# A change to a kernel

A Trainium2 kernel in raw Bass. Each change is traced through the code before it is run; then its result is given, and at the end why.

## The inputs

From the reference program:

~~~python
kernel_name = 'mk_gnn_preln_d4_gnn_r8_d6eeb2'
~~~

The reference program's inputs, by name, type and shape:

~~~text
x: float32 [1250, 512]
src: int32 [21250]
dst: int32 [21250]
edge_attr_128: float32 [21250, 128]
edge_weight: float32 [21250]
edge_weight1: float32 [21250, 1]
L0_gnn_W_self: float32 [512, 512]
L0_gnn_W_neigh: float32 [512, 512]
L0_gnn_bias: float32 [512]
L0_gnn_gamma: float32 [512]
L0_gnn_beta: float32 [512]
L1_gnn_W1: float32 [512, 256]
L1_gnn_b1: float32 [256]
L1_gnn_W2: float32 [256, 512]
L1_gnn_b2: float32 [512]
L2_gnn_W1: float32 [512, 640]
L2_gnn_b1: float32 [512]
L2_gnn_W2: float32 [512, 512]
L2_gnn_b2: float32 [512]
L2_gnn_W_ih: float32 [1536, 512]
L2_gnn_W_hh: float32 [1536, 512]
L2_gnn_b_ih: float32 [1536]
L2_gnn_b_hh: float32 [1536]
L2_gnn_gamma: float32 [512]
L2_gnn_beta: float32 [512]
L2_gnn_run_mean: float32 [512]
L2_gnn_run_var: float32 [512]
L3_gnn_W: float32 [512, 512]
L3_gnn_b: float32 [512]
~~~

## The kernel

This version passes the check below. Parts that the changes do not touch are left out, as marked.

~~~python
from contextlib import ExitStack
from itertools import islice
import concourse.bass as bass
from concourse import mybir
ACT = mybir.ActivationFunctionType
ALU = mybir.AluOpType
AX = mybir.AxisListType
F32 = mybir.dt.float32
F32R = mybir.dt.float32r
BF16 = mybir.dt.bfloat16
I32 = mybir.dt.int32
N = 1250
E = 21250
D = 512
HID = 256
NB = 10
ROW = 17
TR = 7
TE = TR * ROW
NW = 313
GW = [125, 125, 73]
GN = [125, 125, 63]
LB = 125
LT = 18
LCAP = LT * 128
# ... lines 26 to 32 stand in the diff
    def wait(self, *after):
        for t in after:
            if t is None:
                continue
            if isinstance(t, list):
                self.wait(*t)
                continue
            sem, value = t
            if self.seen.get(sem.name, 0) < value:
                self.seen[sem.name] = value
                self.ops.append(lambda e, sem=sem, value=value: e.wait_ge(sem, value))
    def do(self, fn, *after):
        self.wait(*after)
        self.n += 1
        self.ops.append(lambda e: fn(e).then_inc(self.sem, 1))
        return (self.sem, self.n)
    def quiet(self, fn, *after):
        self.wait(*after)
        self.ops.append(fn)
    def last(self):
        return (self.sem, self.n)
    def flag(self, cell, *after):
        self.wait(*after)
        def fn(e):
            self.reg = e.alloc_register("flag_" + self.sem.name)
            e.reg_load(self.reg, cell)
        self.ops.append(fn)
    def note(self):
        self.n += 1
        self.ops.append(lambda e: e.sem_inc(self.sem, 1))
        return (self.sem, self.n)
    def branch(self, fn):
        def op(e):
            with e.If_ne(self.reg, 0):
                fn(e)
        self.ops.append(op)
    def run(self, e):
        for op in self.ops:
            op(e)
class Slot:
    def __init__(self, sem):
        self.sem, self.n = sem, 0
    def load(self, eng, out, in_, *after):
        eng.wait(*after)
        self.n += 16
        eng.ops.append(lambda e: e.dma_start(out, in_).then_inc(self.sem, 16))
        return (self.sem, self.n)
def rows(b):
    return 128 if b < NB - 1 else N - 128 * (NB - 1)
def got(e, sem, n):
    e.wait_ge(sem, n)
    e.sem_inc(sem, -n)
def chain_ops(e, sem, *fns):
    for fn in fns:
        fn(e).then_inc(sem, 1)
        got(e, sem, 1)
def weave(*gens):
    gens = list(gens)
    while gens:
        for g in list(gens):
            if next(g, gens) is gens:
                gens.remove(g)
def seq(*gens):
    for g in gens:
        yield from g
def gnn(nc, io, out):
    ctx = ExitStack()
    sem = lambda name: ctx.enter_context(nc.semaphore(name))
    BASE = 16512
    def sb(name, shape, dt, off):
        return nc.alloc_sbuf_tensor_at(name, shape, dt, offset=BASE + off)
    slots = {}
    def slot(name):
        if name not in slots:
            slots[name] = Slot(sem("d_" + name))
        return slots[name]
    pe, act, dve, pool, sp = (Engine(sem(n)) for n in ("s_pe", "s_act", "s_dve", "s_pool", "s_sp"))
    off = 0
    def const(name, shape, dt):
        nonlocal off
# ... lines 113 to 130 left out
    OC = const("oc", [128, 320], BF16)
    RC = const("rc", [128, 320], BF16)
    P_WP = off
    WP = const("wp", [128, 6, 320], BF16)
# ... lines 135 to 169 left out
    P_Y = P_HI + 51200
# ... lines 171 to 184 left out
    TMP = [sb(f"tmp{i}", [128, 3, TE], F32, P_Y + 5760 + 1440 * i) for i in range(6)]
    TPI = [sb(f"tpi{i}", [128, 3, TE], I32, P_Y + 14400 + 1440 * i) for i in range(2)]
    WR = sb("wr", [128, 2, 128], F32, P_Y + 17280)
# ... lines 188 to 195 left out
    TWF = [sb(f"twf{i}", [128, 2, TE], F32, P_W1 + 3520 + 960 * i) for i in range(2)]
# ... lines 197 to 248 left out
    GW_ = [[[sb(f"gw{i}{p}{mat}", [128, 4, 384], F32R, at + 6144 * ((0, 1), (3, 2))[p][mat]) for mat in range(2)] for p in range(2)] for i, at in enumerate((P_W, P_HI + 20480))]
# ... lines 250 to 267 left out
        pool.do(lambda e, t=t: e.memset(t[:, :, :], 1.0))
    c_nh = pool.do(lambda e: e.memset(NHALF[:, :], -0.5))
    for t in (ONE_B, ONE_F, DR):
        pool.do(lambda e, t=t: e.memset(t[:, :], 1.0))
# ... lines 272 to 298 left out
    act.quiet(lambda e: e.activation(WARM[:, :], NHALF[:1, :1], ACT.Copy), c_nh)
# ... lines 300 to 310 left out
    def row_starts():
# ... lines 312 to 316 left out
        t_cmp.append(t)
# ... lines 318 to 335 left out
    def wsplit(m, k):
        t_wh[m][k] = act.do(lambda e: e.activation(WSN[m][0][:, k, :], WRAW[m][:, k, :], ACT.Copy), l_w[m][k])
        t_wl[m][k] = dve.do(lambda e: e.tensor_tensor(WSN[m][1][:, k, :], WRAW[m][:, k, :], WSN[m][0][:, k, :].bitcast(F32), ALU.subtract), t_wh[m][k])
# ... lines 339 to 351 left out
    def ht_hi(l, b, ps, hi, *after):
        n = rows(b)
        src = ps.rearrange("p (k n) -> p k n", k=4)[:, :, :n]
        t_hth[l, b] = act.do(lambda e: e.activation(hi[:, :, :n], src, ACT.Copy), t_tr[l, b], *after)
    def ht_lo(l, b, ps, hi, lo, *after):
        n = rows(b)
        src = ps.rearrange("p (k n) -> p k n", k=4)[:, :, :n]
        t_htl[l, b] = dve.do(lambda e: e.tensor_tensor(lo[:, :, :n], src, hi[:, :, :n].bitcast(F32), ALU.subtract), t_hth[l, b], *after)
    def sg(b, m):
        n = rows(b)
        ps = bank(2 + 2 * m + b % 2)[:n, :]
# ... lines 363 to 372 left out
    def g_hi(b):
        n = rows(b)
        t_gh[b] = act.do(lambda e: e.activation(G[0][:n, b, :], bank(4 + b % 2)[:n, :], ACT.Copy), t_sg[b])
# ... lines 376 to 379 left out
    def g_lo(b):
        n = rows(b)
        t_gl[b] = dve.do(lambda e: e.tensor_tensor(G[1][:n, b, :], bank(4 + b % 2)[:n, :], G[0][:n, b, :].bitcast(F32), ALU.subtract), t_gh[b])
# ... lines 383 to 402 left out
    trans(0, 1, bank(1))
    for g0, g1, n in ((0, 2, 125), (2, 3, GN[2])):
        t_idx = dve.do(lambda e, g0=g0, g1=g1, n=n: e.tensor_scalar(IDX[:n, g0:g1], bank(6)[:n, g0:g1], float(N - TR), 2.0 * ROW, ALU.min, ALU.mult), t_cnt)
    t_offs = dve.do(lambda e: e.tensor_scalar(OFFF[:, :], bank(6)[:1, 8:18], float(ROW), float(E - LCAP), ALU.mult, ALU.min), t_cnt)
    t_offs = dve.do(lambda e: e.tensor_copy(OFFS[:, :], OFFF[:, :]), t_offs)
    l_gi = [None] * 3
    l_gf = [None] * 3
    for g in range(3):
        for t, src, lst, name in ((GI, io["ei"], l_gi, "gi"), (GF, io["ef"], l_gf, "gf")):
            s = slot(f"{name}{g}")
            pool.wait(t_idx)
            s.n += 16
            pool.ops.append(lambda e, g=g, t=t, src=src, s=s: e.indirect_dma_start(
                t[:GN[g], g, :, :].rearrange("p j c -> p (j c)"), None, src.rearrange("r a (c o) -> (r a c) o", o=1),
                bass.IndirectOffsetOnAxis(ap=IDX[:GN[g], g:g + 1], axis=0)).then_inc(s.sem, 16))
            lst[g] = (s.sem, s.n)
    sp.wait(t_offs)
    s_mi = slot("mi")
    for b in range(NB):
        h, r = divmod(b, 5)
        s_mi.n += 32
        def fn(e, b=b, h=h, r=r):
            v = e.value_load(OFFS[0:1, b:b + 1], min_val=0, max_val=E - LCAP)
            for a in range(2):
                e.dma_start(MI[LT * r:LT * (r + 1), h, a, :], io["sd"][a:a + 1, bass.ds(v, LCAP)].rearrange("a (j p) -> (a j) p", p=128)).then_inc(s_mi.sem, 16)
        sp.ops.append(fn)
    l_mi = (s_mi.sem, s_mi.n)
    t_codes = {}
    t_ct = {}
    t_cd = []
    t_pre = {}
    def codes(g):
        n = GN[g]
        src = GI[:n, g, :, 0:ROW]
        dst = GI[:n, g, :, ROW:2 * ROW]
        v = lambda t: t[:n, g, :].rearrange("p (j c) -> p j c", c=ROW)
        dl, u, m, q4, rc, oc = TMP
        qi, pi = TPI
        tw = TWF[g % 2]
        w = [act.do(lambda e, a=a: e.activation(tw[:n, a, :].rearrange("p (j c) -> p j c", c=ROW), GF[:n, g, :, ROW * a:ROW * (a + 1)], ACT.Copy),
                    l_gf[g], t_ct.get(g - 2), t_codes.get(g - 2)) for a in range(2)]
        a = dve.do(lambda e: e.tensor_scalar(v(dl), dst, WCOL[:n, g:g + 1], -1.5, ALU.subtract, ALU.add), l_gi[g], c_io)
        yield
        b = dve.do(lambda e: e.tensor_scalar(v(qi), src, 7, 2, ALU.logical_shift_right, ALU.logical_shift_left))
        yield
        c = dve.do(lambda e: e.tensor_scalar(v(pi), src, 127, None, ALU.bitwise_and))
        yield
        f = dve.do(lambda e: e.tensor_tensor(v(u), v(dl), v(dl), ALU.mult), a)
        yield
        b = dve.do(lambda e: e.tensor_copy(v(q4), v(qi)), b)
        yield
        c = dve.do(lambda e: e.tensor_copy(v(oc), v(pi)), c)
        yield
        b = dve.do(lambda e: e.tensor_tensor(v(rc), v(dl), v(q4), ALU.add), b)
        yield
        d = dve.do(lambda e: e.tensor_scalar(v(m), v(u), 4.0, 1024.0, ALU.is_gt, ALU.mult), f)
        yield
        d = dve.do(lambda e: e.scalar_tensor_tensor(v(rc), v(rc), 1.5, v(m), ALU.add, ALU.add), b, d)
        yield
        f = dve.do(lambda e: e.tensor_scalar(u[:n, g, :], u[:n, g, :], 4.0, 0.0, ALU.is_lt, ALU.add, accum_out=CNT[:n, g:g + 1]), d, c_ms)
        yield
        for x in range(4):
            f = dve.do(lambda e, x=x: e.tensor_scalar(m[:n, g, :], dl[:n, g, :], x - 1.5, 0.0, ALU.is_equal, ALU.add, accum_out=CDEG[:n, g, 0, x:x + 1]), f, d)
            yield
            f = dve.do(lambda e, x=x: e.tensor_tensor_reduce(q4[:n, g, :], m[:n, g, :], tw[:n, 0, :], 1.0, 0.0, ALU.mult, ALU.add, accum_out=CDEG[:n, g, 1, x:x + 1]), f, w)
            yield
        t_cd.append(f)
        t_codes[g] = [f]
        t_pre[g] = [c, d, w]
    def codes_trans(g):
        n = GN[g]
        oc, rc, tw, ps = TMP[5], TMP[4], TWF[g % 2], bank(6 + g % 2)
        free = [t_cnt, t_offs, t_idx] if g == 0 else ([] if g == 1 else t_codes[0])
        for k, t in enumerate((oc[:n, g, :], rc[:n, g, :], tw[:n, 0, :], tw[:n, 1, :])):
            fn = lambda e, k=k, t=t: e.transpose(ps[:TE, 128 * k:128 * k + n], t, IDENT[:n, :n])
            if k < 3:
                pe.quiet(fn, t_pre[g], c_id, free)
            else:
                t_ct[g] = pe.do(fn)
    def codes_evac(g):
# ... lines 483 to 495 stand in the diff
        yield
        y = dve.do(lambda e: e.tensor_tensor(WP[:TE, 4:6, cols], WR[:TE, :, :n], WP[:TE, 2:4, cols], ALU.subtract), y)
        yield
        t_codes[g].append(y)
    t_c2 = {}
    def codes2():
        t_c2["m"] = dve.do(lambda e: e.tensor_copy(MF[:90, :, :, :], MI[:90, :, :, :]), l_mi)
        yield
    def codes2_trans():
        a = t_c2["m"]
        for a2 in range(2):
            for h in range(2):
                fn = lambda e, a2=a2, h=h: e.transpose(bank(7)[:, 256 * a2 + 90 * h:256 * a2 + 90 * h + 90], MF[:90, h, a2, :], IDENT[:90, :90])
                if (a2, h) == (1, 1):
                    t_c2["t"] = pe.do(fn, a, t_codes[1])
                else:
                    pe.quiet(fn, a, t_codes[1])
    def codes2_evac():
        ps = bank(7)
        x = dve.do(lambda e: e.tensor_copy(SIDX[:, :], ps[:, 0:180]), t_c2["t"])
        yield
        y = dve.do(lambda e: e.tensor_tensor(DLF[:, :], ps[:, 256:436], TBASE[:, :], ALU.subtract), t_c2["t"], c_io)
        yield
        z = dve.do(lambda e: e.tensor_copy(SDL[:, :], DLF[:, :]), y)
        yield
        u = dve.do(lambda e: e.tensor_tensor(DLF[:, :], DLF[:, :], DLF[:, :], ALU.mult), z)
        yield
        u = dve.do(lambda e: e.tensor_scalar(DLF[:, :], DLF[:, :], 62.5 * 62.5, 0.0, ALU.is_lt, ALU.add, accum_out=CNT[:, 3:4]), u)
        yield
        t_c2["c"] = [u, x, y, z]
    def flag():
        c = dve.do(lambda e: e.tensor_reduce(CNT[:, 4:5], CNT[:, 0:3], AX.X, ALU.add), t_codes[2], c_ms)
        p = pe.do(lambda e: e.matmul(bank(7)[:1, 500:502], ONE_F[:, :], CNT[:, 3:5], start=True, stop=True), t_c2["c"], c)
        yield
        f = dve.do(lambda e: e.tensor_scalar(CNT[0:1, 5:7], bank(7)[:1, 500:502], float(E), None, ALU.not_equal), p)
        yield
        f = dve.do(lambda e: e.tensor_tensor(CNT[0:1, 7:8], CNT[0:1, 5:6], CNT[0:1, 6:7], ALU.max), f)
        yield
        t_c2["flag"] = dve.do(lambda e: e.tensor_copy(FLAG[:, :], CNT[0:1, 7:8]), f)
        yield
    degd = nc.dram_tensor("deg_scratch", [2, 128 * NB], F32).ap()
    t_deg = {}
    def degrees():
        for g in range(3):
            l = slot("degd").load(sp, degd[:, 0:4 * NW].rearrange("m (w l) -> w m l", l=4)[125 * g:125 * g + GN[g]], CDEG[:GN[g], g, :, :], t_cd)
        for m in range(2):
            slot("deg").load(sp, DR[NB * m:NB * m + 9, :], degd[m, 0:1152].rearrange("(b p) -> b p", p=128), l, c_ms)
            t_deg["l"] = slot("deg").load(sp, DR[NB * m + 9:NB * m + 10, 0:N - 1152], degd[m:m + 1, 1152:N])
    def degrees_evac():
        t = pe.do(lambda e: e.transpose(bank(0)[:, 0:2 * NB], DR[:, :], IDENT[:2 * NB, :2 * NB]), t_deg["l"], t_hth[0, 8], t_htl[0, 8])
        t_deg["l"] = dve.do(lambda e: e.tensor_copy(DEG[:, :, :], bank(0)[:, 0:2 * NB].rearrange("p (m b) -> p m b", m=2)), t)
        yield
    def dinv1():
        c, w = DEG[:, 0, :], DEG[:, 1, :]
        t = dve.do(lambda e: e.tensor_scalar(RDEG[:, :], c, 1.0, None, ALU.max), t_deg["l"])
        yield
        a = dve.do(lambda e: e.tensor_scalar(w, w, 1.0, None, ALU.add), t_deg["l"])
        yield
        t_deg["r"] = dve.do(lambda e: e.reciprocal(RDEG[:, :], RDEG[:, :]), t)
        yield
        m = dve.do(lambda e: e.tensor_scalar(DMASK[:, :], w, 0.0, None, ALU.is_gt), a)
        yield
        a = dve.do(lambda e: e.tensor_tensor(DTMP[:, :], w, DMASK[:, :], ALU.mult), m)
        yield
        a = dve.do(lambda e: e.tensor_tensor(DTMP[:, :], DTMP[:, :], DMASK[:, :], ALU.subtract), a)
        yield
        a = dve.do(lambda e: e.tensor_scalar(DTMP[:, :], DTMP[:, :], 1.0, None, ALU.add), a)
        yield
        t_deg["p"] = rsqrt(DTMP[:, :], DINV[:, :], a)
    def dinv2():
        t_deg["d"] = dve.do(lambda e: e.tensor_tensor(DINV[:, :], DINV[:, :], DMASK[:, :], ALU.mult), t_deg["p"])
        yield
        yield
    def batch(i, k):
        w0 = 32 * i + 4 * k
        return w0 // 4, w0, min(4, NW - w0)
    NK = [8] * (NB - 1) + [7]
    quarters = [[(i, k) for k in (2 * q, 2 * q + 1) if k < NK[i]] for i in range(NB) for q in range(4)]
    t_oh = {}
    t_build = {}
    def onehots(i, k):
# ... lines 577 to 580 left out
        need = t_codes[min(2, (w0 + nw - 1) // 125)]
        a = dve.do(lambda e: e.tensor_tensor(r[:TE, :, 0, :nw], IO_R[:TE, :, :nw], RC[:TE, sl].unsqueeze(1).to_broadcast([TE, 40, nw]), ALU.is_equal), free, need, c_io)
        yield
        b = dve.do(lambda e: e.tensor_tensor(o[:TE, :, :nw], IO_O[:TE, :, :nw], OC[:TE, sl].unsqueeze(1).to_broadcast([TE, 128, nw]), ALU.is_equal), free)
        yield
        eng = pool if k in (0, 3, 6) else dve
        c = eng.do(lambda e: e.tensor_tensor(r[:TE, :, 1:7, :nw], r[:TE, :, 0:1, :nw].to_broadcast([TE, 40, 6, nw]),
                                             WP[:TE, :, sl].unsqueeze(1).to_broadcast([TE, 40, 6, nw]), ALU.mult), a, free, need)
# ... lines 589 to 599 left out
    def build(i, k):
        x, w0, nw = batch(i, k)
        o, r = OH[x % 4], RR[x % 4]
        ps = pair(x)[:, 512 * (x % 2):512 * (x % 2 + 1)]
        pe.wait(t_oh[x], t_ev.get(pair_before(x)))
        if x == 0:
            pe.wait(t_c2["flag"], t_codes[2])
        if x == 2 * FIRST:
            pe.wait(t_gh[9], t_gl[9], t_gh[8], t_gl[8])
        for j in range(nw):
            c = 128 * j
            for n, (lo, hi, k0, k1) in enumerate(((0, 120, 0, 3), (40, 120, 3, 5), (40, 120, 5, 7))):
                fn = lambda e, j=j, lo=c + lo, hi=c + hi, k0=k0, k1=k1, n=n: e.matmul(
                    ps[:, lo:hi], o[:TE, :, j], r[:TE, :, k0:k1, j].rearrange("p a k -> p k a"), start=(n == 0), stop=(n == 2))
# ... lines 614 to 617 left out
    def evac(i, k):
# ... lines 619 to 623 left out
        for m, (dst, after) in enumerate(((C[i % 2][:, :, :], [t_prw.get(i - 2)]),
# ... lines 625 to 628 left out
            t_ev[x] = act.do(lambda e, d=d, s=s: e.activation(d, s, ACT.Copy), t_build[x], *after)
# ... lines 630 to 647 left out
    def no_codes(e):
        e.memset(RC[:, :], 2000.0).then_inc(q_v, 1)
# ... lines 650 to 685 left out
    def general1_dve(e):
# ... lines 687 to 689 left out
        for m in range(3):
            chain_ops(e, q_v, lambda e: e.memset(SB[:, :], 0.0))
            with e.Fori(0, NB):
                e.memset(SQ[:, :, :], 0.0).then_inc(q_oh, 1)
                with e.Fori(0, SN):
                    got(e, q_ld, 32 if m == 0 else 48)
                    w = SWF[:, 2:3] if m == 0 else SWT[:, 0:1]
                    chain_ops(
# ... lines 698 to 701 left out
                        lambda e: e.tensor_tensor(SWT[:, 1:2], SDI[:, 1, 0:1], SB[:SE, :], ALU.subtract),
# ... lines 703 to 711 left out
                for ps, cols in acc(128 * NB):
                    chain_ops(e, q_v, lambda e: e.tensor_copy(flat[:, cols], ps))
# ... lines 714 to 732 left out
    def general1_pe(e):
        flat = SQ[:, :, :].rearrange("p q d -> p (q d)")
        def spread(start, stop):
            got(e, q_oh, 1)
            for ps, cols in acc(128 * NB):
                t = e.matmul(ps, SO[:, :], flat[:, cols], start=start, stop=stop)
# ... lines 739 to 801 left out
    def w1_split():
        l_w1 = slot("w1raw").load(sp, W1RAW[:, :, :], io["L1_W1"].rearrange("(k p) o -> p k o", p=128), t_codes[2], t_c2["c"])
        t_w1.append(act.do(lambda e: e.activation(W1P[0][:, :, :], W1RAW[:, :, :], ACT.Copy), l_w1))
        t_w1.append(pool.do(lambda e: e.tensor_tensor(W1P[1][:, :, :], W1RAW[:, :, :], W1P[0][:, :, :].bitcast(F32), ALU.subtract), t_w1[0]))
    meta = metadata()
    for b in range(NB):
# ... lines 808 to 819 left out
        weave(sg_lo(b), *([ln0_stats((2 * b + 4, 2 * b + 5))] if b < 3 else []), islice(meta, META if b else 0) if b < NB - 3 else meta)
# ... lines 821 to 858 left out
        ps = bank(2 + i % 2)
# ... lines 860 to 906 left out
        ps = bank(1)[:n, 0:HID]
# ... lines 908 to 918 left out
    def y_hi(j):
        n = rows(j)
        t_yh[j] = act.do(lambda e: e.activation(Y[0][:n, j, :], bank(1)[:n, 0:HID], ACT.Copy, scale=DINV[:n, j:j + 1]), t_y[j], t_deg["d"])
    def y_lo(j):
        n = rows(j)
        t_yl[j] = dve.do(lambda e: e.scalar_tensor_tensor(Y[1][:n, j, :], bank(1)[:n, 0:HID], DINV[:n, j:j + 1], Y[0][:n, j, :].bitcast(F32), ALU.mult, ALU.subtract), t_yh[j])
# ... lines 925 to 937 left out
    for s, batches in enumerate(quarters):
# ... lines 939 to 952 left out
        if q == 0 and i >= 2:
            other.append(l0_sum(i - 2))
        if q == 1 and i >= 2:
            other.append(rstd(1, i - 2))
        if q == 1 and i >= 1:
            add_beta(i - 1)
        if q == 2 and i >= 2:
            other.append(l0_norm(i - 2))
        if q == 2 and i >= 3:
            other.append(lo2(i - 3))
        if q == 3 and i >= 2:
            other.append(rstd(2, i - 2))
# ... lines 965 to 967 left out
        if q == 0 and i >= 4:
            other.append(y_lo(i - 4))
# ... lines 970 to 979 left out
    def a_hi(d):
        t_ah[d] = act.do(lambda e: e.activation(AHI[:, d, :, :], AW[:, d, :, :], ACT.Copy), t_self[d], t_all[d], t_ms9, t_prw[NB - 2 if d == NB - 2 else NB - 1])
    def a_lo(d, eng):
        t_al[d] = eng.do(lambda e: e.tensor_tensor(ALO[:, d, :, :], AW[:, d, :, :], AHI[:, d, :, :].bitcast(F32), ALU.subtract), t_ah[d])
# ... lines 984 to 988 left out
        ps = bank(2 + d // 2)[:n, HID * (d % 2):HID * (d % 2 + 1)]
# ... lines 990 to 998 left out
    def conv1(d):
# ... lines 1000 to 1006 left out
        t_xh[d] = act.do(lambda e: e.activation(X1S[0][:n, d, :], XF[i][:n, :], ACT.Copy), t, l_st[8], l_st[9], built)
        t_xl[d] = dve.do(lambda e: e.tensor_tensor(X1S[1][:n, d, :], XF[i][:n, :], X1S[0][:n, d, :].bitcast(F32), ALU.subtract), t_xh[d])
# ... lines 1009 to 1083 left out
    t_pk = dve.do(lambda e: e.tensor_tensor(PK[:, 12:16], PV[:, 28:32], PK[:, 12:16], ALU.subtract), t)
    t_w2p = [act.do(lambda e: e.activation(W2P[0][:, :, :], W2RAW[:, :, :], ACT.Copy), l_w2, t_y[8], t_y[9])]
    t_w2p.append(pool.do(lambda e: e.tensor_tensor(W2P[1][:, :, :], W2RAW[:, :, :], W2P[0][:, :, :].bitcast(F32), ALU.subtract), t_w2p[0]))
# ... lines 1087 to 1113 left out
    def p2_hi(c):
        for f, h, _, ps in p2_parts(c):
            t_agh[c, f] = act.do(lambda e, h=h, ps=ps: e.activation(h, ps, ACT.Copy), t_p2[c, f], t_p1[9])
    def p2_lo(c):
        for f, h, l, ps in p2_parts(c):
            t_agl[c, f] = dve.do(lambda e, h=h, l=l, ps=ps: e.tensor_tensor(l, ps, h.bitcast(F32), ALU.subtract), t_agh[c, f], t_p1[9])
# ... lines 1120 to 1123 left out
        ps = bank(4 + b % 2)[:n, :]
# ... lines 1125 to 1172 left out
        ps = bank(b % 2)
# ... lines 1174 to 1178 left out
    def p_prod(b):
        n = rows(b)
        ps = bank(6 + b % 2)[:n, :]
# ... lines 1182 to 1188 left out
        t_pb[b] = act.do(lambda e: e.activation(PB[b % 2][:n, :], ps, ACT.Copy), t_p[b], l_pd.get(b - 2), p2)
# ... lines 1190 to 1224 left out
    def va_split(k):
        t_va[0].append(act.do(lambda e: e.activation(VA[0][:, k, :], VARAW[:, k, :], ACT.Copy), l_va, p2))
        t_va[1].append(pool.do(lambda e: e.tensor_tensor(VA[1][:, k, :], VARAW[:, k, :], VA[0][:, k, :].bitcast(F32), ALU.subtract), t_va[0][k]))
# ... lines 1228 to 1231 left out
    t_v1 = t_v1 + [act.do(lambda e: e.activation(V1K[:, :], V1S[:, :], ACT.Copy), l_v1, p2)]
    t_v1.append(dve.do(lambda e: e.tensor_tensor(V1K[32:33, :], V1S[32:33, :], V1K[32:33, :].bitcast(F32), ALU.subtract), t_v1[-1]))
    t_vb = [act.do(lambda e: e.activation(VB[0][:, :], VBRAW[:, :], ACT.Copy), l_vb, p2)]
    t_vb.append(pool.do(lambda e: e.tensor_tensor(VB[1][:, :], VBRAW[:, :], VB[0][:, :].bitcast(F32), ALU.subtract), t_vb[0]))
# ... lines 1236 to 1245 left out
    def k_rows():
# ... lines 1247 to 1253 left out
        t_k.append(dve.do(lambda e: e.tensor_tensor(DK[64:65, :N], DKS[64:65, :N], DK[64:65, :N].bitcast(F32), ALU.subtract), a))
        yield
        t_k.append(dve.do(lambda e: e.tensor_tensor(B2K[32:33, :], B2S[32:33, :], B2K[32:33, :].bitcast(F32), ALU.subtract), b))
        yield
    def v2_split(k):
        t_v2[0].append(act.do(lambda e: e.activation(V2[0][:, k, :], V2RAW[:, k, :], ACT.Copy), l_v2, t_k))
        t_v2[1].append(pool.do(lambda e: e.tensor_tensor(V2[1][:, k, :], V2RAW[:, k, :], V2[0][:, k, :].bitcast(F32), ALU.subtract), t_v2[0][k]))
# ... lines 1261 to 1264 left out
    def load_ea(c):
# ... lines 1266 to 1274 left out
        sp.ops.append(fn)
        l_ea[c] = (s.sem, s.n)
    def ea_split(u):
        raw = EAR[u // 3 % 3][:, 2 * (u % 3):2 * (u % 3) + 2, :]
        hi, lo = EA[u % 4]
        t_ea[u] = act.do(lambda e: e.activation(hi[:, :, :], raw, ACT.Copy), l_ea[u // 3], t_z.get(u - 4), p2)
        t_eal[u] = (pool if u % 2 == 0 else dve).do(lambda e: e.tensor_tensor(lo[:, :, :], raw, hi[:, :, :].bitcast(F32), ALU.subtract), t_ea[u])
# ... lines 1282 to 1294 left out
    def gather(u):
        i, before = zslot(u)
# ... lines 1297 to 1301 left out
        for h in range(2):
            s.n += 16
            pool.ops.append(lambda e, h=h: e.indirect_dma_start(
# ... lines 1305 to 1322 left out
    def z_add(u):
        z = ZP[zslot(u)[0]][:, :, :].rearrange("p h n -> p (h n)")
        if added(u):
            t_zp[u] = act.do(lambda e: e.activation(z, zbank(u), ACT.Copy), t_z[u], t_zl.get(zslot(u)[1]), t_tr[3, 8], t_tr[3, 9], t_hadd[8], t_hadd[9], t_vb, t_v1, t_ss[9], [l_pd[8], l_pd[9]] if u < 8 else None)
# ... lines 1327 to 1331 left out
    def z_lo(k):
        u = order[k]
        t_zl[u] = dve.do(lambda e: e.scalar_tensor_tensor(ZSL[k % 2][:, :, :], ZP[zslot(u)[0]][:, :, :], 0.0, ZSH[k % 3][:, :, :].bitcast(F32), ALU.max, ALU.subtract),
# ... lines 1335 to 1339 left out
        ps = bank(4 + b % 2)[:LB, :]
# ... lines 1341 to 1356 left out
    def t_out(b):
        t_ts[b] = act.do(lambda e: e.activation(TS[b % 2][:LB, :], bank(4 + b % 2)[:LB, :], ACT.Copy), t_scb[b], t_tt.get(b - 2), t_p[9])
# ... lines 1359 to 1361 left out
        ps = bank(4 + b % 2)
# ... lines 1363 to 1368 left out
    def tt_hi(b):
        hi = TT[0][:, :, LB * (b % 2):LB * (b % 2 + 1)]
        t_tth[b] = act.do(lambda e: e.activation(hi, tview(b), ACT.Copy), t_tt[b], t_ag.get(b // 2 - 1), t_tpad)
    def tt_lo(b):
        hi, lo = (TT[p][:, :, LB * (b % 2):LB * (b % 2 + 1)] for p in range(2))
        t_ttl[b] = dve.do(lambda e: e.tensor_tensor(lo, tview(b), hi.bitcast(F32), ALU.subtract), t_tth[b], t_ag.get(b // 2 - 1))
        yield
    def agg(j, m):
        ps = bank(6 + m // 2)[:, 256 * (m % 2):256 * (m % 2 + 1)]
# ... lines 1378 to 1387 left out
    def agg_hi(j):
        src = bank(6, 2).rearrange("p (m n) -> p m n", m=4)[:, :, :2 * LB]
        dst = AGT[0][:, :, 2 * LB * j:2 * LB * (j + 1)]
        t_agth[j] = act.do(lambda e: e.activation(dst, src, ACT.Copy), t_ag[j], t_apad)
    def agg_lo(j):
        src = bank(6, 2).rearrange("p (m n) -> p m n", m=4)[:, :, :2 * LB]
        dst, hi = (AGT[p][:, :, 2 * LB * j:2 * LB * (j + 1)] for p in (1, 0))
        t_agtl[j] = dve.do(lambda e: e.tensor_tensor(dst, src, hi.bitcast(F32), ALU.subtract), t_agth[j], t_apad)
# ... lines 1396 to 1407 left out
    def gw_split(m, *pieces):
        t_gwh.setdefault(m, {}), t_gwl.setdefault(m, {})
        for i in pieces or range(8):
# ... lines 1411 to 1421 left out
            t_gwh[m][i] = act.do(lambda e, raw=raw, h=h: e.activation(h, raw, ACT.Copy), l_gw[m] if m else l_gw[0][i], after)
            eng = pool if m or mat else dve
            t_gwl[m][i] = eng.do(lambda e, raw=raw, h=h, l=l: e.tensor_tensor(l, raw, h.bitcast(F32), ALU.subtract), t_gwh[m][i], after)
# ... lines 1425 to 1460 left out
    def gru(m, c):
# ... lines 1462 to 1466 left out
        after = [t_gd[q], t_gt[q]] if q else [t_sc[NU - 1], t_z[NU - 1], t_v2, list(t_gwh[0].values()), list(t_gwl[0].values())]
# ... lines 1468 to 1475 left out
        t = dve.do(lambda e: e.tensor_tensor(DD, HH, T, ALU.subtract), t_gn[m, c], t_hh[m, c], after)
# ... lines 1477 to 1494 left out
        ps = bank(4 * ((3 * m + c) % 2))
# ... lines 1496 to 1546 left out
    def general2_dve(e):
# ... lines 1548 to 1551 left out
        for g in range(2):
            e.memset(UO[:, :, :], 0.0).then_inc(q_oh, 1)
            with e.Fori(0, SN):
                got(e, q_z, 1)
                chain_ops(
# ... lines 1557 to 1559 left out
                    lambda e: e.tensor_scalar(UF[:, 0:1], UI[:, 1:2], float(62 + 5 * LB * g), None, ALU.subtract),
# ... lines 1561 to 1614 left out
    def consume(k):
        nonlocal rows_made, l_x3
        at = lambda x, *fns: later.setdefault(k + x, []).extend(fns)
# ... lines 1618 to 1620 left out
        if 0 <= v < NU and scatter(v):
            b = order[v] // UB
            at(1, lambda: t_out(b), lambda: fix_t(b))
            at(3, lambda: t_trans(b))
            at(4, lambda: tt_hi(b))
            at(5, lambda: weave(tt_lo(b)))
            if b % 2:
                for m in range(4):
                    at(6 + m, lambda m=m: agg(b // 2, m))
                at(10, lambda: agg_hi(b // 2))
                at(11, lambda: weave(agg_lo(b // 2)))
# ... lines 1632 to 1675 left out
    def w3_split():
        l_w3 = slot("w3raw").load(sp, W3RAW[:, :, :], io["L3_WT"].rearrange("(k p) o -> p k o", p=128), list(t_gwh[3].values()), list(t_gwl[3].values()))
        for k in range(4):
            t_w3[0].append(act.do(lambda e, k=k: e.activation(W3[0][:, k, :], W3RAW[:, k, :], ACT.Copy), l_w3, t_gate[2, 2, 3]))
            t_w3[1].append(pool.do(lambda e, k=k: e.tensor_tensor(W3[1][:, k, :], W3RAW[:, k, :], W3[0][:, k, :].bitcast(F32), ALU.subtract), t_w3[0][k], t_gate[2, 2, 3]))
# ... lines 1681 to 1683 left out
    def a1_split(b):
        n = rows(b)
        t_a1h[b] = act.do(lambda e: e.activation(A1[b % 2][0][:, :, :n], A1R[b % 2][:, :, :n], ACT.Copy), l_a1[b], t_o.get(b - 2), t_gate[3, 2, 3])
        t_a1l[b] = pool.do(lambda e: e.tensor_tensor(A1[b % 2][1][:, :, :n], A1R[b % 2][:, :, :n], A1[b % 2][0][:, :, :n].bitcast(F32), ALU.subtract), t_a1h[b], t_o.get(b - 2))
# ... lines 1688 to 1705 left out
        ps = bank(1 + b % 2)
# ... lines 1707 to 1710 left out
    def g3_prod(b):
        n = rows(b)
        ps = bank(3 * (b % 2))[:n, :]
# ... lines 1714 to 1724 left out
        t_g3h[b] = act.do(lambda e: e.activation(G3[0][:n, b, :], ps, ACT.Copy), t_g3[b], t_gate[3, c, 3], t_hh[3, c])
        t_g3l[b] = dve.do(lambda e: e.tensor_tensor(G3[1][:n, b, :], ps, G3[0][:n, b, :].bitcast(F32), ALU.subtract), t_g3h[b])
    def o_prod(b):
        n = rows(b)
        ps = bank(4 + b % 2)[:n, :]
# ... lines 1730 to 1837 left out
~~~

## The check

Each version is built for the chip and then run in the instruction-level simulator with its race detector on. The run must end, and the outputs must be finite and agree with the reference within bounds. A version can fail by a data race, a semaphore race, a deadlock, NaN or inf, wrong values, a read of memory that it has not written, or a refusal by the build. The simulator fills memory that was never written with NaN and refuses most reads of bytes that still belong to an earlier tile.

## Change 1, to the kernel above

~~~diff
--- before.py
+++ after.py
@@ -26,7 +26,7 @@
 SE = 125
 SN = E // SE
 FIRST = 4
-META = 13
+META = 14
 class Engine:
     def __init__(self, sem):
         self.sem, self.n, self.ops, self.seen = sem, 0, [], {}
@@ -483,13 +483,10 @@
         n = GN[g]
         ps = bank(6 + g % 2)
         cols = slice(125 * g, 125 * g + n)
-        dve.do(lambda e: e.tensor_copy(OC[:TE, cols], ps[:TE, 0:n]), t_ct[g])
-        yield
-        dve.do(lambda e: e.tensor_copy(RC[:TE, cols], ps[:TE, 128:128 + n]))
-        yield
+        for t, at in ((OC, 0), (RC, 128)):
+            t_codes[g].append(act.do(lambda e, t=t, at=at: e.activation(t[:TE, cols], ps[:TE, at:at + n], ACT.Copy), t_ct[g]))
         wps = ps[:TE, 256:512].rearrange("p (a n) -> p a n", a=2)[:, :, :n]
-        y = dve.do(lambda e: e.tensor_copy(WP[:TE, 0:2, cols], wps))
-        yield
+        y = act.do(lambda e: e.activation(WP[:TE, 0:2, cols], wps, ACT.Copy))
         y = dve.do(lambda e: e.tensor_tensor(WR[:TE, :, :n], wps, WP[:TE, 0:2, cols], ALU.subtract), y)
         yield
         y = dve.do(lambda e: e.tensor_copy(WP[:TE, 2:4, cols], WR[:TE, :, :n]), y)
~~~

### Trace

1. The diff in order.
   - `META = 13` becomes 14: the number of `metadata()` steps drawn per `b` in the loop.
   - `codes_evac`, OC and RC: two DVE copies from bank 6+g%2 become two ACT `activation(..., Copy)`. Both tokens go into `t_codes[g]`, and two yields go.
   - `codes_evac`, WP[0:2]: the DVE copy becomes an ACT copy, and its yield goes. The WR subtract stays on DVE.

2. Legality. ACT may read PSUM and write bf16 to SBUF. OC reads columns 0..n, RC 128..128+n, and wps 256..512, all within one 2 KiB bank. For g=0, `cols`=0:125; g=1, 125:250; g=2, 250:313, inside 320. Partitions are :119 on both sides. The lambda binds `t` and `at`; `cols`, `ps`, `wps` belong to one generator call. `y` is passed as a token, not captured.

3. Are the ACT reads ordered after the transposes? The OC copy waits `t_ct[g]`, the fourth PE transpose. The first three are `quiet`, and the Trainium skill's TensorE page says matmuls complete in program order, so this token covers all four. RC and WP follow on the same ACT queue. Closed.

4. Does DVE read the bank while ACT reads it? The Trainium skill's PSUM page counts read against read as a collision. The only DVE read is `dve.do(... wps, WP[:TE, 0:2, cols], ALU.subtract), y)`. `y` is the WP token, third on ACT's FIFO. With g=0 as the first trip, if OC is token k, RC is k+1 and y is k+2. DVE starts at k+2, after both earlier reads. This wait also orders its SBUF read of WP[0:2]. The remaining two DVE operations touch WR and WP only, chained by y.

5. Is bank 6 free for g=2? `codes_trans(2)` waits `t_codes[0]`: f, OC, RC and the final WP[4:6] token, the last being later than the DVE wps read. Bank 7: `codes2_trans` waits `t_codes[1]` likewise. The placement of these calls inside `metadata()` is left out, but its internal order is not changed. `build` at x=0 makes PE wait `t_codes[2]`, whose ACT tokens exceed those of groups 0 and 1.

6. Do consumers see ACT's writes? `onehots` passes `need` to the RC read. Batch 31 has w0=124, nw=4, so need = t_codes[127//125=1] while column 124 belongs to g=0. ACT's g=1 tokens are larger than its g=0 tokens, and the final DVE token likewise. The OC read has only `free`, yet it follows the RC operation on DVE, whose wait on ACT came first. Pool passes `need` itself. The last batch, w0=312, takes t_codes[2].

7. Does DVE's lost wait on `t_ct[g]` expose a buffer? DVE waits y, and y's queue waited `t_ct[g]`, so the order holds transitively before DVE goes on. TWF rewriting in `codes(2)` sits on ACT and waits `t_ct[0]`. W1RAW waits `t_codes[2]`. WR is written and read by DVE alone: the next group's write follows the previous group's read on one engine.

8. `no_codes` memsets RC on a branch. `flag()` takes `t_codes[2]` when called; its position relative to the last evac is left out. DVE's WR subtract for g=2 waits y, after the RC copy on ACT, so an evac traced before the branch orders it anyhow.

9. Can ACT's new wait deadlock? Each `do` waits only on tokens already created, so the trace order is a valid order for all queues. An ACT wait on its own token, in `codes(2)`, concerns an earlier instruction. Closed.

10. Steps of META. Printed yields: `codes` 18×3=54, `codes_evac` 6×3=18 before and 3×3=9 now, `codes2` 1, `codes2_evac` 5, `flag` 4. That is 82 before and 73 now. Drawn by b=1..6: 78 before, 84 now, so these pieces end at b=6 instead of b=7. `islice` past the end is harmless. Does anything drawn early need a later token? `degrees_evac` indexes `t_hth[0, 8]`, which may not exist at b=6. Whether it belongs to `metadata()` is left out; `dinv1` and `dinv2` being split around `rsqrt` suggests separate placement. This remains open.

11. Values. WP's parts stay consistent because the residual uses the stored WP[0:2]. OC codes are integers up to 127, exact in bf16. In-range RC codes are compared as before; a Copy has no other arithmetic.

12. Weighing. The riskiest new access is the DVE read of wps in a bank that ACT reads, closed by the trailing `y` on the subtract. The unseen placement behind META is the residual risk, and no printed line shows it failing. The forecast is a pass.

Verdict before the run: it passes the check (chance of passing: 82 in 100).

### Result

The version failed with a data race.

~~~text
RaceCondition: Single-core race (core 0)
WRITE(wr_132) without proper synchronization with prior op READ(wr_132) which is DVE instruction #114, but this WRITE is only synchronized with DVE instructions through #113.
Prior Instruction I-6499 : DVE TensorTensor wait:S[s_dve]>=105 out=[dt.bfloat16@wp_61_set+1280:[[1920, 119], [320, 2], [1, 125]]] in=[dt.float32@wr_132_set:[[256, 119], [128, 2], [1, 125]], dt.bfloat16@wp_61_set+640:[[1920, 119], [320, 2], [1, 125]]] op=AluOpType.subtract  update:S[s_dve]++1
Current Instruction I-6501 : DVE TensorTensor wait:S[s_act]>=32 out=[dt.float32@wr_132_set:[[256, 119], [128, 2], [1, 125]]] in=[dt.float32@PS_set+3840:[[4096, 119], [128, 2], [1, 125]], dt.bfloat16@wp_61_set+125:[[1920, 119], [320, 2], [1, 125]]] op=AluOpType.subtract  update:S[s_dve]++1
~~~

## Trying a fix

The message names two DVE subtractions. I-6499 ends group 0: it reads WR and writes WP[4:6] (offset 1280, columns from 0), waiting only for `s_dve` 105. I-6501 begins group 1: it overwrites WR, reads WP from column 125, and waits only for `s_act` 32. That covers DVE through #113, while the reader is #114. Before the change, the WP[0:2] copy was a DVE operation, and the subtraction waited for its token, which counted the previous group's WR read too. `y = act.do(...)` took that self-wait away; program order on one engine does not replace it. The repair has to supply a DVE wait or an explicit drain covering the last WR reader. `dve.last()` on the subtraction does so without depending on when the generator appends to `t_codes`. This line is WR's only printed rewrite, for group 2 as well.

~~~diff
--- before.py
+++ after.py
@@ -488,5 +488,5 @@
         wps = ps[:TE, 256:512].rearrange("p (a n) -> p a n", a=2)[:, :, :n]
         y = act.do(lambda e: e.activation(WP[:TE, 0:2, cols], wps, ACT.Copy))
-        y = dve.do(lambda e: e.tensor_tensor(WR[:TE, :, :n], wps, WP[:TE, 0:2, cols], ALU.subtract), y)
+        y = dve.do(lambda e: e.tensor_tensor(WR[:TE, :, :n], wps, WP[:TE, 0:2, cols], ALU.subtract), y, dve.last())
         yield
         y = dve.do(lambda e: e.tensor_copy(WP[:TE, 2:4, cols], WR[:TE, :, :n]), y)
~~~

`dve.last()` is evaluated when the subtraction is queued, so it includes the previous group's final WR read. The ACT token stays and still orders the bank and WP[0:2]. The added wait concerns only earlier DVE work, so it adds no cycle and no token or space. Groups 1 and 2 are both covered. What remains is a second fault, hidden by the first, in left-out code that leaned on the removed DVE copies or the new META placement. A pass is likely. Chance of passing: 87 in 100.

The patched version passed the check.

The run confirms that the race on `WR` is gone and that no further fault shows in the check; the patched version was not run on a chip. The patch cures the fault and keeps the whole change. `dve.last()` also waits for any later DVE work already queued, and in group 0 it waits although no earlier group has read `WR`. "That covers DVE through #113" credits the `s_act` wait; I-6499's own wait for `s_dve` 105, earlier on that queue, likely gives that order.

## Why change 1 failed

The rule comes from the message: a compute instruction's write needs a wait or an explicit drain that covers the completion of the last compute read of the same bytes, even when both instructions run on VectorE. Before the change that cover was incidental. The subtract's wait on `y` was there for WP[0:2], and it reached the `WR` read only because both tokens counted on `s_dve`.

On a chip this is unclear (not run). The Trainium skill calls VectorE's queue strict FIFO on its PSUM page, and its VectorE page describes a pipeline flush after each op, which makes overtaking a read unlikely. The stale data it measures without a semaphore is a read-after-write, while this is a write-after-read.

The trace in hindsight. Step 7 went wrong: "WR is written and read by DVE alone: the next group's write follows the previous group's read on one engine." It assumed queue order gives completion order for the checker. The code itself shows otherwise: `y` is passed between successive DVE operations in `codes_evac`, and `do` then waits on its own semaphore.

Step 7 also asked only about the lost wait on `t_ct[g]`. Writing down which semaphore `y` counts on, before and after, would have shown the other lost wait. The ACT copies wait only for `t_ct[g]`, and for g=1 `codes_trans` sets `free` to `[]`, so PE takes no wait on `t_codes[0]` there. PE does wait for `t_pre[1]`, which holds DVE tokens of `codes(1)`. Whether those come after group 0's last `WR` read depends on the order inside `metadata()`, which is left out; the message shows that they do not cover it.

The yield counts of step 10, 82 and 73 for the printed generators, recount correctly. The residual risk that step 12 placed behind `META` did not show in the run of the patched version.

To carry over. When a producer moves to another engine, its token changes semaphore: for each scratch buffer reused across loop trips, check that the next write still waits, directly or through others, for the last read's completion, even when both are on VectorE.
